# A change to a kernel

A Trainium2 kernel in Tile for eight cores. Each change is traced through the code before it is run; then its result is given, and at the end why.

## The inputs

From the reference program:

~~~python
kernel_name = 'mk_seq_postln_d1_jaxref_r4_88f30e'
~~~

The reference program's inputs, by name, type and shape, before any split over the cores:

~~~text
L0_attn_x: bfloat16 [16, 512, 256]
L0_attn_qkv_w: bfloat16 [768, 256]
L0_attn_proj_w: bfloat16 [256, 256]
L0_attn_proj_b: bfloat16 [256]
L0_attn_slopes: bfloat16 [16]
L0_ffn_routing_W: bfloat16 [8, 256]
L0_ffn_expert_bias: bfloat16 [8]
L0_ffn_sW1: bfloat16 [256, 128]
L0_ffn_sb1: bfloat16 [128]
L0_ffn_sW2: bfloat16 [128, 256]
L0_ffn_sb2: bfloat16 [256]
L0_ffn_rW1: bfloat16 [8, 256, 128]
L0_ffn_rb1: bfloat16 [8, 128]
L0_ffn_rW2: bfloat16 [8, 128, 256]
L0_ffn_rb2: bfloat16 [8, 256]
~~~

## The kernel

This version passes the check below.

~~~python
import math
import ml_dtypes
import numpy as np
from concourse import bass, mybir
from concourse.bass import MemoryType
BF = mybir.dt.bfloat16
F32 = mybir.dt.float32
ACT = mybir.ActivationFunctionType
ALU = mybir.AluOpType
AX = mybir.AxisListType
EXP_SET = "natural_log_exp_and_others"
SILU_SET = "silu_and_others"
GROUPS = [(0, 6), (6, 5), (11, 5)]
GROUP_OF = [g for g, (_, n) in enumerate(GROUPS) for _ in range(n)]
KR = 96
def input_shard_spec():
    return {"L0_attn_x": (("core_a", "core_b", "hbm"), None, None)}
def _constants():
    bf = ml_dtypes.bfloat16
    ident = np.eye(128, dtype=np.float32)
    perm = np.zeros((128, 128), np.float32)
    for j in range(128):
        base, d = j // 16 * 16, j % 16
        perm[base + (d + 8) % 16, j] = 1.0
    inv = (1.0 / 10000.0 ** (np.arange(0, 16, 2, dtype=np.float32) / np.float32(16))).astype(np.float32)
    ang = (np.arange(512, dtype=np.float32)[:, None] * inv[None, :]).astype(np.float32)
    sin = np.tile(np.sin(ang), (1, 2)).T
    cos = np.tile(np.cos(ang), (1, 2)).T
    sgn = np.where(np.arange(16) < 8, -1.0, 1.0)[:, None]
    cost = np.tile(cos, (8, 1))
    sint = np.tile(sin * sgn, (8, 1))
    dist = np.minimum(np.arange(128)[:, None] - np.arange(128)[None, :], 0).astype(np.float32)
    hmask = np.zeros((128, 16), np.float32)
    amask = np.zeros((128, 16), np.float32)
    amask[KR : KR + 11] = 1.0
    for g0, n in GROUPS:
        for i in range(n):
            hmask[i * 16 : i * 16 + 16, g0 + i] = 1.0
    k = np.arange(512)
    krow = np.zeros((32, 512), np.float32)
    krow[0] = k % 128
    krow[1] = k // 128 * 128
    krow[2:11] = 1.0
    qrow = np.zeros((32, 512), np.float32)
    qrow[0:2] = 1.0
    for i in range(9):
        qrow[2 + i] = -(2.0**i) * (k >> i & 1)
    pack = lambda *a: np.ascontiguousarray(np.concatenate(a, axis=1).astype(bf))
    ind = np.zeros((8, 4, 2, 256), np.float32)
    for e in range(8):
        ind[e, e // 2, e % 2, :] = 1.0
    return (
        pack(ident, perm),
        pack(cost, sint),
        pack(dist, hmask, amask),
        pack(krow, qrow),
        pack(ind.reshape(8, 2048)),
    )
def kernel(tc, ins, outs):
    nc = tc.nc
    x_in = ins["L0_attn_x"]
    out = outs[0]
    consts = [nc.inline_tensor(a, name=f"const{i}") for i, a in enumerate(_constants())]
    groups = [list(range(8))]
    with (
        tc.tile_pool(name="const", bufs=1) as cp,
        tc.tile_pool(name="big", bufs=1) as bp,
        tc.tile_pool(name="work", bufs=2) as wp,
        tc.tile_pool(name="dram", bufs=1, space=MemoryType.DRAM) as dp,
        tc.tile_pool(name="ppool", bufs=5) as pp,
        tc.tile_pool(name="ps", bufs=2, space=MemoryType.PSUM) as ps_s,
        tc.tile_pool(name="po", bufs=1, space=MemoryType.PSUM) as ps_o,
        tc.tile_pool(name="ph", bufs=2, space=MemoryType.PSUM) as ps_h,
        tc.tile_pool(name="py", bufs=1, space=MemoryType.PSUM) as ps_y,
        nc.allow_low_precision(reason="bf16 activations"),
        tc.manual_schedule(engines={mybir.EngineType.PE, mybir.EngineType.Activation}),
    ):
        idp = cp.tile([128, 256], BF, name="idp")
        nc.sync.dma_start(out=idp[:], in_=consts[0][:, :])
        ident, perm = idp[:, 0:128], idp[:, 128:256]
        xs = bp.tile([128, 8, 256], BF, name="xs")
        xv = x_in[:, :, :].flatten_outer_dims().rearrange("(t p) c -> p t c", p=128)
        nc.scalar.dma_start(out=xs[:, 0:4, :], in_=xv[:, 0:4, :])
        wn = bp.tile([128, 6, 256], BF, name="wn")
        wv = ins["L0_attn_qkv_w"][:, :].rearrange("(t p) c -> p t c", p=128)
        nc.sync.dma_start(out=wn[:, 0:4:2, :], in_=wv[:, 0:4:2, :])
        cst = cp.tile([128, 2, 512], BF, name="cst")
        nc.sync.dma_start(out=cst[:], in_=consts[1][:, :].rearrange("p (t n) -> p t n", t=2))
        nc.scalar.dma_start(out=wn[:, 4:6, :], in_=wv[:, 4:6, :])
        dm = cp.tile([128, 160], BF, name="dm")
        nc.sync.dma_start(out=dm[:], in_=consts[2][:, :])
        dist, hmask, amask = dm[:, 0:128], dm[:, 128:144], dm[:, 144:160]
        slb = cp.tile([128, 16], BF, name="slb")
        nc.scalar.dma_start(out=slb[:], in_=ins["L0_attn_slopes"][:].unsqueeze(0).to_broadcast([128, 16]))
        nc.sync.dma_start(out=wn[:, 1:4:2, :], in_=wv[:, 1:4:2, :])
        kt = bp.tile([128, 2, 2, 3, 512], BF, name="kt")
        qg = bp.tile([128, 2, 3, 512], BF, name="qg")
        kq = consts[3][:, :].rearrange("r (t n) -> r t n", t=2)
        for b in range(2):
            nc.gpsimd.dma_start(out=kt[KR:128, 1, b, :, :], in_=kq[:, 0:1, :].to_broadcast([32, 3, 512]))
            nc.gpsimd.dma_start(out=qg[KR:128, b, :, :], in_=kq[:, 1:2, :].to_broadcast([32, 3, 512]))
        nc.sync.dma_start(out=xs[:, 4:8, :], in_=xv[:, 4:8, :])
        pwn = bp.tile([128, 2, 256], BF, name="pwn")
        nc.sync.dma_start(out=pwn[:], in_=ins["L0_attn_proj_w"][:, :].rearrange("(t p) c -> p t c", p=128))
        pbb = bp.tile([128, 256], BF, name="pbb")
        nc.sync.dma_start(out=pbb[:], in_=ins["L0_attn_proj_b"][:].unsqueeze(0).to_broadcast([128, 256]))
        rwn = cp.tile([8, 256], BF, name="rwn")
        nc.sync.dma_start(out=rwn[:], in_=ins["L0_ffn_routing_W"][:, :])
        ebb = cp.tile([128, 8], BF, name="ebb")
        nc.sync.dma_start(out=ebb[:], in_=ins["L0_ffn_expert_bias"][:].unsqueeze(0).to_broadcast([128, 8]))
        w1 = bp.tile([128, 9, 2, 128], BF, name="w1")
        for e in range(8):
            nc.sync.dma_start(out=w1[:, e, :, :], in_=ins["L0_ffn_rW1"][e, :, :].rearrange("(t p) h -> p t h", p=128))
        nc.sync.dma_start(out=w1[:, 8, :, :], in_=ins["L0_ffn_sW1"][:, :].rearrange("(t p) h -> p t h", p=128))
        w2 = bp.tile([128, 9, 256], BF, name="w2")
        nc.sync.dma_start(out=w2[:, 0:8, :], in_=ins["L0_ffn_rW2"][:, :, :].rearrange("e h d -> h e d"))
        nc.sync.dma_start(out=w2[:, 8, :], in_=ins["L0_ffn_sW2"][:, :])
        ind = cp.tile([8, 4, 512], BF, name="ind")
        nc.sync.dma_start(out=ind[:], in_=consts[4][:, :].rearrange("e (a n) -> e a n", a=4))
        b1n = cp.tile([9, 128], BF, name="b1n")
        nc.sync.dma_start(out=b1n[0:8, :], in_=ins["L0_ffn_rb1"][:, :])
        nc.sync.dma_start(out=b1n[8:9, :], in_=ins["L0_ffn_sb1"][:].unsqueeze(0))
        b2 = cp.tile([9, 256], BF, name="b2")
        nc.sync.dma_start(out=b2[0:8, :], in_=ins["L0_ffn_rb2"][:, :])
        nc.sync.dma_start(out=b2[8:9, :], in_=ins["L0_ffn_sb2"][:].unsqueeze(0))
        nc.scalar.preload_act_table_set(EXP_SET)
        qm = bp.tile([128, 16, 1024], BF, name="qm")
        U32 = mybir.dt.uint32
        warm = cp.tile([128, 512], BF, name="warm")
        nc.vector.memset(warm[:], 0.0)
        for b in range(2):
            nc.gpsimd.memset(kt[KR:128, 0, b, :, :].bitcast(U32), 0)
            nc.gpsimd.memset(kt[64:KR, :, b, 1:3, :].bitcast(U32), 0)
            nc.gpsimd.memset(qg[64:KR, b, 1:3, :].bitcast(U32), 0)
        sl8 = cp.tile([128, 16], F32, name="sl8")
        nc.vector.tensor_scalar(sl8[:], slb[:], 8.0, None, op0=ALU.mult)
        sv = cp.tile([128, 16], F32, name="sv")
        nc.vector.scalar_tensor_tensor(sv[:], slb[:], 32.0, amask, op0=ALU.mult, op1=ALU.mult)
        nc.vector.tensor_add(sv[:], sv[:], hmask)
        edec = bp.tile([128, 16, 128], BF, name="edec")
        vt = bp.tile([128, 8, 16, 17], BF, name="vt")
        nc.vector.memset(vt[:, :, :, 16:17], 1.0)
        cT = bp.tile([9, 4, 256], BF, name="cT")
        nc.vector.memset(cT[:], 1.0)
        wT = bp.tile([128, 2, 4, 256], BF, name="wT")
        xT = bp.tile([128, 2, 2, 512], BF, name="xT")
        vpT = bp.tile([128, 2, 2, 256], BF, name="vpT")
        wps = ps_h.tile([128, 512], F32, name="h")
        for i in range(9):
            nc.tensor.matmul(wps[:], lhsT=warm[:, 0:128], rhs=warm[:], start=True, stop=True)
        def xpose8(dst, srcs, engine, pool=None, name="s"):
            t = (pool or ps_s).tile([128, 1024], BF, name=name)
            for i, (src, idm) in enumerate(srcs):
                nc.tensor.transpose(t[:, i * 128 : (i + 1) * 128], src, idm)
            for i, d in enumerate(dst):
                e = engine if engine != "both" else ("act" if i % 2 == 0 else "dve")
                w = 1024 // len(dst)
                src = t[:, i * w : (i + 1) * w]
                if len(d.shape) == 3:
                    src = src.rearrange("p (a n) -> p a n", a=d.shape[1])
                if e == "act":
                    nc.scalar.copy(d, src)
                else:
                    nc.vector.tensor_copy(d, src)
        def cchunk(t, cc):
            return t[:, cc * 128 : (cc + 1) * 128]
        def w_pose(half, engine, **kw):
            srcs = []
            for cc in range(2):
                for t in (half, 2 + half):
                    for idm in (ident, perm):
                        srcs.append((cchunk(wn[:, t, :], cc), idm))
            xpose8([wT[:, cc, :, half * 128 : half * 128 + 128] for cc in range(2)], srcs, engine, **kw)
        def x_pose(b, engine, **kw):
            srcs = [(cchunk(xs[:, b * 4 + t, :], cc), ident) for cc in range(2) for t in range(4)]
            xpose8([xT[:, b, cc, :] for cc in range(2)], srcs, engine, **kw)
        def vp_pose(engine, **kw):
            srcs = []
            for w, base in ((wn, 4), (pwn, 0)):
                for cc in range(2):
                    for t in range(2):
                        srcs.append((cchunk(w[:, base + t, :], cc), ident))
            xpose8([vpT[:, a, :, :].rearrange("p c n -> p (c n)") for a in range(2)], srcs, engine, **kw)
        x_pose(0, "both")
        w_pose(0, "both")
        def rope(b, g, which, pool, lo=0, hi=512):
            g0, n = GROUPS[g]
            R = n * 16
            w = hi - lo
            tmp = wp.tile([128, 2, 512], BF, name="ropetmp")
            parts = None
            if pool == "s":
                t = ps_s.tile([128, 2, 512], F32, name="s")
                parts = [t[0:R, r, 0:w] for r in range(2)]
            for r in range(2):
                dst = parts[r] if parts else ps_h.tile([128, 512], F32, name="h")[0:R, 0:w]
                for cc in range(2):
                    nc.tensor.matmul(
                        dst,
                        lhsT=wT[:, cc, which * 2 + r, g0 * 16 : g0 * 16 + R],
                        rhs=xT[:, b, cc, lo:hi],
                        start=cc == 0,
                        stop=cc == 1,
                    )
                if not parts:
                    nc.vector.tensor_mul(tmp[0:R, r, 0:w], dst, cst[0:R, r, lo:hi])
                    yield
            if parts:
                nc.vector.tensor_mul(tmp[0:R, :, 0:w], t[0:R, :, 0:w], cst[0:R, :, lo:hi])
            a0, a1 = tmp[0:R, 0, 0:w], tmp[0:R, 1, 0:w]
            if which == 1:
                nc.vector.tensor_add(kt[0:R, 0, b, g, lo:hi], a0, a1)
                if parts:
                    nc.vector.tensor_add(kt[0:R, 1, b, g, lo:hi], a0, a1)
                else:
                    nc.gpsimd.tensor_copy(kt[0:R, 1, b, g, lo:hi], kt[0:R, 0, b, g, lo:hi])
            else:
                nc.vector.tensor_add(qg[0:R, b, g, lo:hi], a0, a1)
            yield
        def qmask(b, h, lo=0, hi=512):
            nc.vector.tensor_scalar(
                qm[:, h, b * 512 + lo : b * 512 + hi],
                qg[:, b, GROUP_OF[h], lo:hi],
                sv[:, h : h + 1],
                None,
                op0=ALU.mult,
            )
        def group(b, g, pool="h"):
            yield from rope(b, g, 1, pool)
            yield from rope(b, g, 0, pool)
            g0, n = GROUPS[g]
            for h in range(g0, g0 + n):
                qmask(b, h)
                if (h - g0) % 2:
                    yield
            yield
        def vproj(b, pair):
            t = ps_h.tile([128, 2, 256], F32, name="h")
            for i in range(2):
                tok = pair * 2 + i
                for cc in range(2):
                    nc.tensor.matmul(
                        t[:, i, :],
                        lhsT=xT[:, b, cc, tok * 128 : tok * 128 + 128],
                        rhs=vpT[:, 0, cc, :],
                        start=cc == 0,
                        stop=cc == 1,
                    )
            nc.vector.tensor_copy(
                vt[:, b * 4 + pair * 2 : b * 4 + pair * 2 + 2, :, 0:16],
                t[:].rearrange("p t (h d) -> p t h d", h=16),
            )
            yield
        def run(gen):
            for _ in gen:
                pass
        run(rope(0, 0, 1, "s"))
        run(rope(0, 0, 0, "s", 0, 256))
        for h in range(2):
            qmask(0, h, 0, 256)
        for h in range(16):
            nc.scalar.activation(edec[:, h, :], dist, ACT.Exp, scale=sl8[:, h : h + 1])
        done = set()
        def startup():
            for h in range(2, 6):
                qmask(0, h, 0, 256)
            done.add(("q", 0, 0, 0))
            yield
            vp_pose("dve", pool=ps_h, name="h")
            yield from vproj(0, 0)
            yield from vproj(0, 1)
            done.add(("v", 0))
            w_pose(1, "dve", pool=ps_h, name="h")
            for g in range(1, 3):
                yield from group(0, g)
                done.add(("q", 0, 0, g))
                done.add(("q", 0, 2, g))
            yield from rope(0, 0, 0, "h", 256, 512)
            for h in range(6):
                qmask(0, h, 256, 512)
                if h % 2:
                    yield
            done.add(("q", 0, 2, 0))
            x_pose(1, "dve", pool=ps_h, name="h")
            yield
            yield from small_pose()
            done.add("small")
            yield from vproj(1, 0)
            yield from vproj(1, 1)
            done.add(("v", 1))
            for g in range(3):
                yield from group(1, g)
                done.add(("q", 1, 0, g))
                done.add(("q", 1, 2, g))
        prep = startup()
        def need(key):
            while key not in done:
                next(prep, None)
        xb = bp.tile([128, 8, 256], BF, name="xb")
        for t in range(8):
            nc.gpsimd.tensor_add(xb[:, t, :], xs[:, t, :], pbb[:])
        rwT = cp.tile([128, 2, 8], BF, name="rwT")
        b1T = cp.tile([128, 9], F32, name="b1T")
        def small_pose():
            t = ps_h.tile([128, 512], BF, name="h")
            for cc in range(2):
                nc.tensor.transpose(t[:, cc * 8 : cc * 8 + 8], cchunk(rwn[:], cc), ident[0:8, 0:8])
            nc.tensor.transpose(t[:, 16:25], b1n[:], ident[0:9, 0:9])
            nc.vector.tensor_copy(rwT[:], t[:, 0:16].rearrange("p (c e) -> p c e", c=2))
            nc.vector.tensor_copy(b1T[:], t[:, 16:25])
            yield
        units = [(b, j) for b in range(2) for j in (0, 2)]
        p_tiles = {}
        pv_tiles = {}
        o_tiles = {}
        def scores(n):
            u, h = divmod(n, 16)
            b, j0 = units[u]
            g = GROUP_OF[h]
            q0 = b * 512 + j0 * 128
            s = ps_s.tile([128, 4, 256], F32, name="s")
            for kb in range(4):
                def mm(biased, c0, c1):
                    nc.tensor.matmul(
                        s[:, kb, c0:c1],
                        lhsT=kt[:, biased, b, g, kb * 128 : kb * 128 + 128],
                        rhs=qm[:, h, q0 + c0 : q0 + c1],
                        start=True,
                        stop=True,
                    )
                if kb < j0:
                    mm(1, 0, 256)
                elif kb == j0:
                    mm(0, 0, 128)
                    mm(1, 128, 256)
                else:
                    mm(0, 0, 256)
            p = pp.tile([128, 1280], BF, name="p")
            nc.scalar.activation(p[:, 0:1024], s[:].rearrange("p k q -> p (k q)"), ACT.Exp, scale=0.25)
            d = p[:, j0 * 256 : j0 * 256 + 768].rearrange("p (a n) -> p a n", a=2)[:, :, 0:128]
            nc.gpsimd.tensor_mul(d, d, edec[:, h, :].unsqueeze(1).to_broadcast([128, 2, 128]))
            p_tiles[n] = p
        def pv(n):
            u, h = divmod(n, 16)
            b, j0 = units[u]
            p = p_tiles.pop(n)
            hb, hi = divmod(h, 8)
            if hi == 0:
                pv_tiles[u] = ps_o.tile([128, 2, 8, 17], F32, name="o")
            o = pv_tiles[u]
            for jq in range(2):
                for kb in range(4):
                    nc.tensor.matmul(
                        o[:, jq, hi, :],
                        lhsT=p[:, kb * 256 + jq * 128 : kb * 256 + jq * 128 + 128],
                        rhs=vt[:, b * 4 + kb, h, :],
                        start=kb == 0,
                        stop=kb == 3,
                    )
            if hi == 7:
                if hb == 0:
                    o_tiles[u] = wp.tile([128, 2, 256], BF, name="osb")
                r = wp.tile([128, 2, 8], F32, name="rsum")
                nc.vector.reciprocal(r[:], o[:, :, :, 16])
                nc.vector.tensor_mul(
                    o_tiles[u][:, :, hb * 128 : hb * 128 + 128].rearrange("p j (h d) -> p j h d", h=8),
                    o[:, :, :, 0:16],
                    r[:].unsqueeze(3).to_broadcast([128, 2, 8, 16]),
                )
        st = {}
        eps = cp.tile([128, 1], F32, name="eps")
        nc.vector.memset(eps[:], 1e-5)
        def layernorm_stats(y, tag):
            mv = wp.tile([128, 2, 2], F32, name="mv" + tag)
            for t in range(2):
                stats = wp.tile([128, 6], F32, name="bst" + tag)
                nc.vector.bn_stats(stats[:], y[:, t, :])
                nc.vector.bn_aggr(mv[:, t, :], stats[:])
            return mv
        def layernorm_rstd(mv, tag):
            rstd = wp.tile([128, 2], F32, name="rstd" + tag)
            nc.scalar.activation(rstd[:], mv[:, :, 1], ACT.Ln, bias=eps[:])
            nc.scalar.activation(rstd[:], rstd[:], ACT.Exp, scale=-0.5)
            return rstd
        def layernorm_apply(dst, y, mv, rstd):
            for t in range(2):
                nc.vector.tensor_scalar(
                    dst[:, t, :], y[:, t, :], mv[:, t, 0:1], rstd[:, t : t + 1], op0=ALU.subtract, op1=ALU.mult
                )
        def post(u, tail=False):
            b, j0 = units[u]
            t0 = b * 4 + j0
            osb = o_tiles[u]
            ot = ps_h.tile([128, 2, 256], BF, name="h")
            for cc in range(2):
                for t in range(2):
                    nc.tensor.transpose(ot[:, cc, t * 128 : t * 128 + 128], cchunk(osb[:, t, :], cc), ident)
            osT = wp.tile([128, 2, 256], BF, name="osT")
            nc.vector.tensor_copy(osT[:], ot[:])
            yield
            y = ps_y.tile([128, 2, 256], F32, name="y")
            nc.tensor.matmul(y[:], lhsT=ident, rhs=xb[:, t0 : t0 + 2, :], start=True, stop=False)
            for t in range(2):
                for cc in range(2):
                    nc.tensor.matmul(
                        y[:, t, :],
                        lhsT=osT[:, cc, t * 128 : t * 128 + 128],
                        rhs=vpT[:, 1, cc, :],
                        start=False,
                        stop=t == 1 and cc == 1,
                    )
            mv = layernorm_stats(y, "a")
            yield
            rstd = layernorm_rstd(mv, "a")
            x1 = wp.tile([128, 2, 256], BF, name="x1")
            layernorm_apply(x1, y, mv, rstd)
            yield
            xt = ps_h.tile([128, 2, 256], BF, name="h")
            for cc in range(2):
                for t in range(2):
                    nc.tensor.transpose(xt[:, cc, t * 128 : t * 128 + 128], cchunk(x1[:, t, :], cc), ident)
            x1T = wp.tile([128, 2, 256], BF, name="x1T")
            nc.vector.tensor_copy(x1T[:], xt[:])
            yield
            lg_ps = ps_h.tile([128, 2, 8], F32, name="h")
            for t in range(2):
                for cc in range(2):
                    nc.tensor.matmul(
                        lg_ps[:, t, :],
                        lhsT=x1T[:, cc, t * 128 : t * 128 + 128],
                        rhs=rwT[:, cc, :],
                        start=cc == 0,
                        stop=cc == 1,
                    )
            lg = wp.tile([128, 2, 8], F32, name="lg")
            nc.vector.tensor_add(lg[:], lg_ps[:], ebb[:].unsqueeze(1).to_broadcast([128, 2, 8]))
            ab = wp.tile([128, 2, 8], F32, name="ab")
            nc.vector.scalar_tensor_tensor(ab[:], lg[:], -1.0, lg[:], op0=ALU.mult, op1=ALU.min)
            yield
            sp = wp.tile([128, 2, 8], F32, name="sp")
            nc.scalar.activation(sp[:], ab[:], ACT.Exp)
            nc.scalar.activation(sp[:], sp[:], ACT.Ln, bias=1.0)
            nc.vector.scalar_tensor_tensor(sp[:], lg[:], 0.0, sp[:], op0=ALU.max, op1=ALU.add)
            yield
            av = wp.tile([128, 2, 8], F32, name="av")
            nc.scalar.activation(av[:], sp[:], ACT.Ln)
            nc.scalar.activation(av[:], av[:], ACT.Exp, scale=0.5)
            cw = wp.tile([128, 2, 8], BF, name="cw")
            for t in range(2):
                mx = wp.tile([128, 8], F32, name="mx")
                nc.vector.max(mx[:], lg[:, t, :])
                nc.vector.scalar_tensor_tensor(
                    cw[:, t, :], lg[:, t, :], mx[:, 1:2], av[:, t, :], op0=ALU.is_ge, op1=ALU.mult
                )
            yield
            hs = wp.tile([128, 9, 256], BF, name="hs")
            g = wp.tile([128, 8, 256], BF, name="g")
            cwb = wp.tile([128, 8, 256], BF, name="cwb")
            wide = {}
            def hidden(half):
                wide[half] = t = ps_s.tile([128, 4, 256], F32, name="s")
                for pair in range(2):
                    nc.tensor.matmul(
                        t[:, pair * 2 : pair * 2 + 2, :],
                        lhsT=b1n[0:8, :],
                        rhs=ind[:, half * 2 + pair, :],
                        start=True,
                        stop=False,
                    )
                    for i in range(2):
                        for cc in range(2):
                            nc.tensor.matmul(
                                t[:, pair * 2 + i, :],
                                lhsT=w1[:, half * 4 + pair * 2 + i, cc, :],
                                rhs=x1T[:, cc, :],
                                start=False,
                                stop=i == 1 and cc == 1,
                            )
            def hidden_shared():
                wide[2] = t = ps_h.tile([128, 256], F32, name="h")
                for cc in range(2):
                    nc.tensor.matmul(t[:], lhsT=w1[:, 8, cc, :], rhs=x1T[:, cc, :], start=cc == 0, stop=cc == 1)
            def silu(half):
                if half == 2:
                    nc.scalar.activation(hs[:, 8, :], wide[2][:], ACT.Silu, bias=b1T[:, 8:9])
                else:
                    nc.scalar.activation(
                        hs[:, half * 4 : half * 4 + 4, :].rearrange("p e n -> p (e n)"),
                        wide[half][:].rearrange("p e n -> p (e n)"),
                        ACT.Silu,
                    )
            def weigh(half, weights):
                nc.vector.tensor_mul(g[:, half * 4 : half * 4 + 4, :], hs[:, half * 4 : half * 4 + 4, :], weights)
            def second(e):
                for t in range(2):
                    nc.tensor.matmul(
                        y[:, t, :],
                        lhsT=(g[:, e, :] if e < 8 else hs[:, 8, :])[:, t * 128 : t * 128 + 128],
                        rhs=w2[:, e, :],
                        start=False,
                        stop=e == 7 and t == 1,
                    )
            if tail:
                hidden(0)
                hidden(1)
                hidden_shared()
            ct_ps = ps_h.tile([8, 256], BF, name="h")
            for t in range(2):
                nc.tensor.transpose(ct_ps[:, t * 128 : t * 128 + 128], cw[:, t, :], ident)
            nc.vector.tensor_copy(cT[0:8, u, :], ct_ps[:])
            if not tail:
                cd = dp.tile([8, 256], BF, name=f"cd{u}")
                nc.sync.dma_start(out=cd[:], in_=cT[0:8, u, :])
                nc.sync.dma_start(
                    out=cwb[:].rearrange("p e n -> p (e n)"),
                    in_=cd[:].flatten().unsqueeze(0).to_broadcast([128, 2048]),
                )
                yield
                hidden(0)
                hidden(1)
                hidden_shared()
            nc.scalar.preload_act_table_set(SILU_SET)
            silu(0)
            silu(1)
            silu(2)
            nc.scalar.preload_act_table_set(EXP_SET)
            yield
            y = ps_y.tile([128, 2, 256], F32, name="y")
            nc.tensor.matmul(y[:], lhsT=ident, rhs=x1[:], start=True, stop=False)
            for t in range(2):
                nc.tensor.matmul(
                    y[:, t, :], lhsT=cT[:, u, t * 128 : t * 128 + 128], rhs=b2[:], start=False, stop=False
                )
            yield
            if tail:
                for half in range(2):
                    t = ps_s.tile([128, 4, 256], F32, name="s")
                    for e in range(4):
                        for k in range(2):
                            nc.tensor.matmul(
                                t[:, e, k * 128 : k * 128 + 128],
                                lhsT=cw[:, k, half * 4 + e : half * 4 + e + 1].to_broadcast([128, 128]),
                                rhs=ident,
                                start=True,
                                stop=True,
                            )
                    weigh(half, t[:])
            else:
                weigh(0, cwb[:, 0:4, :])
                weigh(1, cwb[:, 4:8, :])
                yield
            for i, e in enumerate([8, 0, 1, 2, 3, 4, 5, 6, 7]):
                second(e)
                if i % 3 == 2:
                    yield
            mv = layernorm_stats(y, "b")
            yield
            rstd = layernorm_rstd(mv, "b")
            res = wp.tile([128, 2, 256], BF, name="res")
            layernorm_apply(res, y, mv, rstd)
            every = bp.tile([128, 8, 512], BF, name=f"every{u}")
            with tc.collective(replica_groups=groups, shared_outs=[every[:]], sems=1) as cc:
                (recv,) = cc.sems
                inc = cc.remote_dma_broadcast_einops(
                    every[:],
                    res[:].rearrange("p t c -> p (t c)"),
                    remote_sem=recv,
                    repeat="R p f -> S p R f",
                )
                cc.wait_inc(recv, inc, acquire=[every[:]])
            for t in range(2):
                ov = out[:, :, :].rearrange("(r b) (j p) c -> b j p r c", b=2, p=128)[b, j0 + t]
                nc.sync.dma_start(out=ov, in_=every[:, :, t * 256 : t * 256 + 256])
            yield
        def chain(*gens):
            for g in gens:
                yield from g
        fillers = []
        LAG = 2
        N = 64
        for n in range(N):
            u, h = divmod(n, 16)
            b, j0 = units[u]
            if u and h == LAG:
                need("small")
                fillers.append(post(u - 1))
            if n >= 2:
                need(("q", b, j0, GROUP_OF[h]))
            scores(n)
            next(prep, None)
            for f in list(fillers):
                if next(f, "end") == "end":
                    fillers.remove(f)
            if n >= LAG:
                need(("v", units[(n - LAG) // 16][0]))
                pv(n - LAG)
        for n in range(N - LAG, N):
            pv(n)
        for f in fillers:
            run(f)
        run(post(3, True))
~~~

## The check

Each version is built for the chip and then run in the instruction-level simulator with its race detector on. The run must end, and the outputs must be finite and agree with the reference within bounds. A version can fail by a data race, a semaphore race, a deadlock, NaN or inf, wrong values, a read of memory that it has not written, or a refusal by the build. The simulator fills memory that was never written with NaN and refuses most reads of bytes that still belong to an earlier tile. Tile gives a tile its slot at its first write; tiles of one tag take their slots in the order in which the code first writes them, while other ready work may be reordered; a deadlock over slots is found when the kernel is built.

## Change 1, to the kernel above

~~~diff
--- before.py
+++ after.py
@@ -115,8 +115,8 @@
         w2 = bp.tile([128, 9, 256], BF, name="w2")
         nc.sync.dma_start(out=w2[:, 0:8, :], in_=ins["L0_ffn_rW2"][:, :, :].rearrange("e h d -> h e d"))
         nc.sync.dma_start(out=w2[:, 8, :], in_=ins["L0_ffn_sW2"][:, :])
-        ind = cp.tile([8, 4, 512], BF, name="ind")
-        nc.sync.dma_start(out=ind[:], in_=consts[4][:, :].rearrange("e (a n) -> e a n", a=4))
+        ind = cp.tile([8, 8, 256], BF, name="ind")
+        nc.sync.dma_start(out=ind[:], in_=consts[4][:, :].rearrange("e (a n) -> e a n", a=8))
         b1n = cp.tile([9, 128], BF, name="b1n")
         nc.sync.dma_start(out=b1n[0:8, :], in_=ins["L0_ffn_rb1"][:, :])
         nc.sync.dma_start(out=b1n[8:9, :], in_=ins["L0_ffn_sb1"][:].unsqueeze(0))
@@ -140,8 +140,6 @@
         edec = bp.tile([128, 16, 128], BF, name="edec")
         vt = bp.tile([128, 8, 16, 17], BF, name="vt")
         nc.vector.memset(vt[:, :, :, 16:17], 1.0)
-        cT = bp.tile([9, 4, 256], BF, name="cT")
-        nc.vector.memset(cT[:], 1.0)
         wT = bp.tile([128, 2, 4, 256], BF, name="wT")
         xT = bp.tile([128, 2, 2, 512], BF, name="xT")
         vpT = bp.tile([128, 2, 2, 256], BF, name="vpT")
@@ -295,7 +293,8 @@
         prep = startup()
         def need(key):
             while key not in done:
-                next(prep, None)
+                stopped = next(prep, "end") == "end"
+                assert key in done or not stopped, key
         xb = bp.tile([128, 8, 256], BF, name="xb")
         for t in range(8):
             nc.gpsimd.tensor_add(xb[:, t, :], xs[:, t, :], pbb[:])
@@ -309,121 +308,139 @@
             nc.vector.tensor_copy(rwT[:], t[:, 0:16].rearrange("p (c e) -> p c e", c=2))
             nc.vector.tensor_copy(b1T[:], t[:, 16:25])
             yield
-        units = [(b, j) for b in range(2) for j in (0, 2)]
+        units = [(0, 0, 2), (0, 2, 2), (1, 0, 2), (1, 2, 1), (1, 3, 1)]
+        tiles = []
+        for u, (_, _, w) in enumerate(units):
+            hw = 2 // w
+            tiles += [(u, h) for h in range(0, 16, hw)]
         p_tiles = {}
         pv_tiles = {}
         o_tiles = {}
         def scores(n):
-            u, h = divmod(n, 16)
-            b, j0 = units[u]
-            g = GROUP_OF[h]
+            u, h0 = tiles[n]
+            b, j0, w = units[u]
             q0 = b * 512 + j0 * 128
-            s = ps_s.tile([128, 4, 256], F32, name="s")
-            for kb in range(4):
-                def mm(biased, c0, c1):
-                    nc.tensor.matmul(
-                        s[:, kb, c0:c1],
-                        lhsT=kt[:, biased, b, g, kb * 128 : kb * 128 + 128],
-                        rhs=qm[:, h, q0 + c0 : q0 + c1],
-                        start=True,
-                        stop=True,
-                    )
-                if kb < j0:
-                    mm(1, 0, 256)
-                elif kb == j0:
-                    mm(0, 0, 128)
-                    mm(1, 128, 256)
-                else:
-                    mm(0, 0, 256)
-            p = pp.tile([128, 1280], BF, name="p")
-            nc.scalar.activation(p[:, 0:1024], s[:].rearrange("p k q -> p (k q)"), ACT.Exp, scale=0.25)
-            d = p[:, j0 * 256 : j0 * 256 + 768].rearrange("p (a n) -> p a n", a=2)[:, :, 0:128]
-            nc.gpsimd.tensor_mul(d, d, edec[:, h, :].unsqueeze(1).to_broadcast([128, 2, 128]))
+            W = w * 128
+            s = ps_s.tile([128, 2 // w, 4, W], F32, name="s")
+            for i in range(2 // w):
+                h = h0 + i
+                g = GROUP_OF[h]
+                for kb in range(4):
+                    def mm(biased, c0, c1):
+                        nc.tensor.matmul(
+                            s[:, i, kb, c0:c1],
+                            lhsT=kt[:, biased, b, g, kb * 128 : kb * 128 + 128],
+                            rhs=qm[:, h, q0 + c0 : q0 + c1],
+                            start=True,
+                            stop=True,
+                        )
+                    if kb < j0:
+                        mm(1, 0, W)
+                    elif kb == j0:
+                        mm(0, 0, 128)
+                        if w == 2:
+                            mm(1, 128, 256)
+                    else:
+                        mm(0, 0, W)
+            p = pp.tile([128, 1408], BF, name="p")
+            nc.scalar.activation(p[:, 0:1024], s[:].rearrange("p i k q -> p (i k q)"), ACT.Exp, scale=0.25)
+            if w == 2:
+                d = p[:, j0 * 256 : j0 * 256 + 768].rearrange("p (a n) -> p a n", a=2)[:, :, 0:128]
+                nc.gpsimd.tensor_mul(d, d, edec[:, h0, :].unsqueeze(1).to_broadcast([128, 2, 128]))
+            else:
+                d = p[:, j0 * 128 : j0 * 128 + 1024].rearrange("p (a n) -> p a n", a=2)[:, :, 0:128]
+                nc.gpsimd.tensor_mul(d, d, edec[:, h0 : h0 + 2, :])
             p_tiles[n] = p
         def pv(n):
-            u, h = divmod(n, 16)
-            b, j0 = units[u]
+            u, h0 = tiles[n]
+            b, j0, w = units[u]
+            W = w * 128
             p = p_tiles.pop(n)
-            hb, hi = divmod(h, 8)
-            if hi == 0:
-                pv_tiles[u] = ps_o.tile([128, 2, 8, 17], F32, name="o")
-            o = pv_tiles[u]
-            for jq in range(2):
-                for kb in range(4):
-                    nc.tensor.matmul(
-                        o[:, jq, hi, :],
-                        lhsT=p[:, kb * 256 + jq * 128 : kb * 256 + jq * 128 + 128],
-                        rhs=vt[:, b * 4 + kb, h, :],
-                        start=kb == 0,
-                        stop=kb == 3,
+            for i in range(2 // w):
+                h = h0 + i
+                hb, hi = divmod(h, 8)
+                if hi == 0:
+                    pv_tiles[u] = ps_o.tile([128, w, 8, 17], F32, name="o")
+                o = pv_tiles[u]
+                for jq in range(w):
+                    for kb in range(4):
+                        c = (i * 4 + kb) * W + jq * 128
+                        nc.tensor.matmul(
+                            o[:, jq, hi, :],
+                            lhsT=p[:, c : c + 128],
+                            rhs=vt[:, b * 4 + kb, h, :],
+                            start=kb == 0,
+                            stop=kb == 3,
+                        )
+                if hi == 7:
+                    if hb == 0:
+                        o_tiles[u] = wp.tile([128, w, 256], BF, name="osb")
+                    r = wp.tile([128, w, 8], F32, name="rsum")
+                    nc.vector.reciprocal(r[:], o[:, :, :, 16])
+                    nc.vector.tensor_mul(
+                        o_tiles[u][:, :, hb * 128 : hb * 128 + 128].rearrange("p j (h d) -> p j h d", h=8),
+                        o[:, :, :, 0:16],
+                        r[:].unsqueeze(3).to_broadcast([128, w, 8, 16]),
                     )
-            if hi == 7:
-                if hb == 0:
-                    o_tiles[u] = wp.tile([128, 2, 256], BF, name="osb")
-                r = wp.tile([128, 2, 8], F32, name="rsum")
-                nc.vector.reciprocal(r[:], o[:, :, :, 16])
-                nc.vector.tensor_mul(
-                    o_tiles[u][:, :, hb * 128 : hb * 128 + 128].rearrange("p j (h d) -> p j h d", h=8),
-                    o[:, :, :, 0:16],
-                    r[:].unsqueeze(3).to_broadcast([128, 2, 8, 16]),
-                )
-        st = {}
         eps = cp.tile([128, 1], F32, name="eps")
         nc.vector.memset(eps[:], 1e-5)
-        def layernorm_stats(y, tag):
-            mv = wp.tile([128, 2, 2], F32, name="mv" + tag)
-            for t in range(2):
+        def layernorm_stats(y, w, tag):
+            mv = wp.tile([128, w, 2], F32, name="mv" + tag)
+            for t in range(w):
                 stats = wp.tile([128, 6], F32, name="bst" + tag)
                 nc.vector.bn_stats(stats[:], y[:, t, :])
                 nc.vector.bn_aggr(mv[:, t, :], stats[:])
             return mv
-        def layernorm_rstd(mv, tag):
-            rstd = wp.tile([128, 2], F32, name="rstd" + tag)
+        def layernorm_rstd(mv, w, tag):
+            rstd = wp.tile([128, w], F32, name="rstd" + tag)
             nc.scalar.activation(rstd[:], mv[:, :, 1], ACT.Ln, bias=eps[:])
             nc.scalar.activation(rstd[:], rstd[:], ACT.Exp, scale=-0.5)
             return rstd
-        def layernorm_apply(dst, y, mv, rstd):
-            for t in range(2):
+        def layernorm_apply(dst, y, mv, rstd, w):
+            for t in range(w):
                 nc.vector.tensor_scalar(
                     dst[:, t, :], y[:, t, :], mv[:, t, 0:1], rstd[:, t : t + 1], op0=ALU.subtract, op1=ALU.mult
                 )
         def post(u, tail=False):
-            b, j0 = units[u]
+            b, j0, w = units[u]
+            W = w * 128
             t0 = b * 4 + j0
+            ybank, yname = (ps_o, "o") if tail else (ps_y, "y")
             osb = o_tiles[u]
-            ot = ps_h.tile([128, 2, 256], BF, name="h")
+            ot = ps_h.tile([128, 2, W], BF, name="h")
             for cc in range(2):
-                for t in range(2):
+                for t in range(w):
                     nc.tensor.transpose(ot[:, cc, t * 128 : t * 128 + 128], cchunk(osb[:, t, :], cc), ident)
-            osT = wp.tile([128, 2, 256], BF, name="osT")
+            osT = wp.tile([128, 2, W], BF, name="osT")
             nc.vector.tensor_copy(osT[:], ot[:])
-            yield
-            y = ps_y.tile([128, 2, 256], F32, name="y")
-            nc.tensor.matmul(y[:], lhsT=ident, rhs=xb[:, t0 : t0 + 2, :], start=True, stop=False)
-            for t in range(2):
+            yield W * 2
+            y = ybank.tile([128, w, 256], F32, name=yname)
+            for t in range(w):
                 for cc in range(2):
                     nc.tensor.matmul(
                         y[:, t, :],
                         lhsT=osT[:, cc, t * 128 : t * 128 + 128],
                         rhs=vpT[:, 1, cc, :],
-                        start=False,
-                        stop=t == 1 and cc == 1,
+                        start=cc == 0,
+                        stop=cc == 1,
                     )
-            mv = layernorm_stats(y, "a")
-            yield
-            rstd = layernorm_rstd(mv, "a")
-            x1 = wp.tile([128, 2, 256], BF, name="x1")
-            layernorm_apply(x1, y, mv, rstd)
-            yield
-            xt = ps_h.tile([128, 2, 256], BF, name="h")
+            ya = wp.tile([128, w, 256], F32, name="ya")
+            nc.vector.tensor_add(ya[:], y[:], xb[:, t0 : t0 + w, :])
+            mv = layernorm_stats(ya, w, "a")
+            yield W * 4
+            rstd = layernorm_rstd(mv, w, "a")
+            x1 = wp.tile([128, w, 256], BF, name="x1")
+            layernorm_apply(x1, ya, mv, rstd, w)
+            yield 0
+            xt = ps_h.tile([128, 2, W], BF, name="h")
             for cc in range(2):
-                for t in range(2):
+                for t in range(w):
                     nc.tensor.transpose(xt[:, cc, t * 128 : t * 128 + 128], cchunk(x1[:, t, :], cc), ident)
-            x1T = wp.tile([128, 2, 256], BF, name="x1T")
+            x1T = wp.tile([128, 2, W], BF, name="x1T")
             nc.vector.tensor_copy(x1T[:], xt[:])
-            yield
-            lg_ps = ps_h.tile([128, 2, 8], F32, name="h")
-            for t in range(2):
+            yield W * 2
+            lg_ps = ps_h.tile([128, w, 8], F32, name="h")
+            for t in range(w):
                 for cc in range(2):
                     nc.tensor.matmul(
                         lg_ps[:, t, :],
@@ -432,133 +449,137 @@
                         start=cc == 0,
                         stop=cc == 1,
                     )
-            lg = wp.tile([128, 2, 8], F32, name="lg")
-            nc.vector.tensor_add(lg[:], lg_ps[:], ebb[:].unsqueeze(1).to_broadcast([128, 2, 8]))
-            ab = wp.tile([128, 2, 8], F32, name="ab")
+            lg = wp.tile([128, w, 8], F32, name="lg")
+            nc.vector.tensor_add(lg[:], lg_ps[:], ebb[:].unsqueeze(1).to_broadcast([128, w, 8]))
+            ab = wp.tile([128, w, 8], F32, name="ab")
             nc.vector.scalar_tensor_tensor(ab[:], lg[:], -1.0, lg[:], op0=ALU.mult, op1=ALU.min)
-            yield
-            sp = wp.tile([128, 2, 8], F32, name="sp")
+            yield 100
+            sp = wp.tile([128, w, 8], F32, name="sp")
             nc.scalar.activation(sp[:], ab[:], ACT.Exp)
             nc.scalar.activation(sp[:], sp[:], ACT.Ln, bias=1.0)
             nc.vector.scalar_tensor_tensor(sp[:], lg[:], 0.0, sp[:], op0=ALU.max, op1=ALU.add)
-            yield
-            av = wp.tile([128, 2, 8], F32, name="av")
+            yield 0
+            av = wp.tile([128, w, 8], F32, name="av")
             nc.scalar.activation(av[:], sp[:], ACT.Ln)
             nc.scalar.activation(av[:], av[:], ACT.Exp, scale=0.5)
-            cw = wp.tile([128, 2, 8], BF, name="cw")
-            for t in range(2):
+            cw = wp.tile([128, w, 8], BF, name="cw")
+            for t in range(w):
                 mx = wp.tile([128, 8], F32, name="mx")
                 nc.vector.max(mx[:], lg[:, t, :])
                 nc.vector.scalar_tensor_tensor(
                     cw[:, t, :], lg[:, t, :], mx[:, 1:2], av[:, t, :], op0=ALU.is_ge, op1=ALU.mult
                 )
-            yield
-            hs = wp.tile([128, 9, 256], BF, name="hs")
-            g = wp.tile([128, 8, 256], BF, name="g")
-            cwb = wp.tile([128, 8, 256], BF, name="cwb")
+            yield 0
+            E = 1024 // W
+            hs = wp.tile([128, 9, W], BF, name="hs")
+            g = wp.tile([128, 8, W], BF, name="g")
+            cwb = wp.tile([128, 8, W], BF, name="cwb")
             wide = {}
-            def hidden(half):
-                wide[half] = t = ps_s.tile([128, 4, 256], F32, name="s")
-                for pair in range(2):
+            def hidden(part):
+                wide[part] = t = ps_s.tile([128, E, W], F32, name="s")
+                per = E // 2
+                for bank in range(2):
+                    e0 = part * E + bank * per
                     nc.tensor.matmul(
-                        t[:, pair * 2 : pair * 2 + 2, :],
+                        t[:, bank * per : bank * per + per, :],
                         lhsT=b1n[0:8, :],
-                        rhs=ind[:, half * 2 + pair, :],
+                        rhs=ind[:, e0 : e0 + per, 0:W],
                         start=True,
                         stop=False,
                     )
-                    for i in range(2):
+                    for i in range(per):
                         for cc in range(2):
                             nc.tensor.matmul(
-                                t[:, pair * 2 + i, :],
-                                lhsT=w1[:, half * 4 + pair * 2 + i, cc, :],
+                                t[:, bank * per + i, :],
+                                lhsT=w1[:, e0 + i, cc, :],
                                 rhs=x1T[:, cc, :],
                                 start=False,
-                                stop=i == 1 and cc == 1,
+                                stop=i == per - 1 and cc == 1,
                             )
             def hidden_shared():
-                wide[2] = t = ps_h.tile([128, 256], F32, name="h")
+                wide["s"] = t = ps_h.tile([128, W], F32, name="h")
                 for cc in range(2):
                     nc.tensor.matmul(t[:], lhsT=w1[:, 8, cc, :], rhs=x1T[:, cc, :], start=cc == 0, stop=cc == 1)
-            def silu(half):
-                if half == 2:
-                    nc.scalar.activation(hs[:, 8, :], wide[2][:], ACT.Silu, bias=b1T[:, 8:9])
-                else:
-                    nc.scalar.activation(
-                        hs[:, half * 4 : half * 4 + 4, :].rearrange("p e n -> p (e n)"),
-                        wide[half][:].rearrange("p e n -> p (e n)"),
-                        ACT.Silu,
-                    )
-            def weigh(half, weights):
-                nc.vector.tensor_mul(g[:, half * 4 : half * 4 + 4, :], hs[:, half * 4 : half * 4 + 4, :], weights)
+            def silu(part):
+                nc.scalar.activation(
+                    hs[:, part * E : part * E + E, :].rearrange("p e n -> p (e n)"),
+                    wide[part][:].rearrange("p e n -> p (e n)"),
+                    ACT.Silu,
+                )
+            def weigh(part, weights):
+                nc.vector.tensor_mul(g[:, part * E : part * E + E, :], hs[:, part * E : part * E + E, :], weights)
             def second(e):
-                for t in range(2):
+                for t in range(w):
                     nc.tensor.matmul(
                         y[:, t, :],
                         lhsT=(g[:, e, :] if e < 8 else hs[:, 8, :])[:, t * 128 : t * 128 + 128],
                         rhs=w2[:, e, :],
                         start=False,
-                        stop=e == 7 and t == 1,
+                        stop=e == 7 and t == w - 1,
                     )
+            parts = range(8 // E)
             if tail:
-                hidden(0)
-                hidden(1)
+                for part in parts:
+                    hidden(part)
                 hidden_shared()
-            ct_ps = ps_h.tile([8, 256], BF, name="h")
-            for t in range(2):
+            ct_ps = ps_h.tile([8, W], BF, name="h")
+            for t in range(w):
                 nc.tensor.transpose(ct_ps[:, t * 128 : t * 128 + 128], cw[:, t, :], ident)
-            nc.vector.tensor_copy(cT[0:8, u, :], ct_ps[:])
+            cT = wp.tile([9, W], BF, name="cT")
+            nc.vector.memset(cT[:], 1.0)
+            nc.vector.tensor_copy(cT[0:8, :], ct_ps[:])
             if not tail:
-                cd = dp.tile([8, 256], BF, name=f"cd{u}")
-                nc.sync.dma_start(out=cd[:], in_=cT[0:8, u, :])
+                cd = dp.tile([8, W], BF, name=f"cd{u}")
+                nc.sync.dma_start(out=cd[:], in_=cT[0:8, :])
                 nc.sync.dma_start(
                     out=cwb[:].rearrange("p e n -> p (e n)"),
-                    in_=cd[:].flatten().unsqueeze(0).to_broadcast([128, 2048]),
+                    in_=cd[:].flatten().unsqueeze(0).to_broadcast([128, 8 * W]),
                 )
-                yield
-                hidden(0)
-                hidden(1)
+                yield W
+                for part in parts:
+                    hidden(part)
                 hidden_shared()
             nc.scalar.preload_act_table_set(SILU_SET)
-            silu(0)
-            silu(1)
-            silu(2)
+            for part in parts:
+                silu(part)
+            nc.scalar.activation(hs[:, 8, :], wide["s"][:], ACT.Silu, bias=b1T[:, 8:9])
             nc.scalar.preload_act_table_set(EXP_SET)
-            yield
-            y = ps_y.tile([128, 2, 256], F32, name="y")
+            yield W * 18 + 2048
+            y = ybank.tile([128, w, 256], F32, name=yname)
             nc.tensor.matmul(y[:], lhsT=ident, rhs=x1[:], start=True, stop=False)
-            for t in range(2):
+            for t in range(w):
                 nc.tensor.matmul(
-                    y[:, t, :], lhsT=cT[:, u, t * 128 : t * 128 + 128], rhs=b2[:], start=False, stop=False
+                    y[:, t, :], lhsT=cT[:, t * 128 : t * 128 + 128], rhs=b2[:], start=False, stop=False
                 )
-            yield
+            yield W * 4
             if tail:
-                for half in range(2):
-                    t = ps_s.tile([128, 4, 256], F32, name="s")
-                    for e in range(4):
-                        for k in range(2):
+                for part in parts:
+                    t = ps_s.tile([128, E, W], F32, name="s")
+                    for e in range(E):
+                        for k in range(w):
                             nc.tensor.matmul(
                                 t[:, e, k * 128 : k * 128 + 128],
-                                lhsT=cw[:, k, half * 4 + e : half * 4 + e + 1].to_broadcast([128, 128]),
+                                lhsT=cw[:, k, part * E + e : part * E + e + 1].to_broadcast([128, 128]),
                                 rhs=ident,
                                 start=True,
                                 stop=True,
                             )
-                    weigh(half, t[:])
+                    weigh(part, t[:])
             else:
-                weigh(0, cwb[:, 0:4, :])
-                weigh(1, cwb[:, 4:8, :])
-                yield
+                for part in parts:
+                    weigh(part, cwb[:, part * E : part * E + E, :])
+                yield 0
+            step = 3 if w == 1 else 2
             for i, e in enumerate([8, 0, 1, 2, 3, 4, 5, 6, 7]):
                 second(e)
-                if i % 3 == 2:
-                    yield
-            mv = layernorm_stats(y, "b")
-            yield
-            rstd = layernorm_rstd(mv, "b")
-            res = wp.tile([128, 2, 256], BF, name="res")
-            layernorm_apply(res, y, mv, rstd)
-            every = bp.tile([128, 8, 512], BF, name=f"every{u}")
+                if i % step == step - 1:
+                    yield step * w * 256
+            mv = layernorm_stats(y, w, "b")
+            yield 0
+            rstd = layernorm_rstd(mv, w, "b")
+            res = wp.tile([128, w, 256], BF, name="res")
+            layernorm_apply(res, y, mv, rstd, w)
+            every = bp.tile([128, 8, w * 256], BF, name=f"every{u}")
             with tc.collective(replica_groups=groups, shared_outs=[every[:]], sems=1) as cc:
                 (recv,) = cc.sems
                 inc = cc.remote_dma_broadcast_einops(
@@ -568,34 +589,41 @@
                     repeat="R p f -> S p R f",
                 )
                 cc.wait_inc(recv, inc, acquire=[every[:]])
-            for t in range(2):
+            for t in range(w):
                 ov = out[:, :, :].rearrange("(r b) (j p) c -> b j p r c", b=2, p=128)[b, j0 + t]
                 nc.sync.dma_start(out=ov, in_=every[:, :, t * 256 : t * 256 + 256])
-            yield
-        def chain(*gens):
-            for g in gens:
-                yield from g
-        fillers = []
+            yield 0
         LAG = 2
-        N = 64
+        N = len(tiles)
+        posts = []
+        waiting = []
+        def advance(gen):
+            return next(gen, None)
         for n in range(N):
-            u, h = divmod(n, 16)
-            b, j0 = units[u]
-            if u and h == LAG:
+            u, h = tiles[n]
+            b, j0, w = units[u]
+            if u and tiles[n - LAG][0] == u and tiles[n - LAG][1] == 0:
                 need("small")
-                fillers.append(post(u - 1))
+                waiting.append(post(u - 1))
             if n >= 2:
-                need(("q", b, j0, GROUP_OF[h]))
+                need(("q", b, min(j0, 2), GROUP_OF[h + 2 // w - 1]))
             scores(n)
-            next(prep, None)
-            for f in list(fillers):
+            advance(prep)
+            if not posts and waiting:
+                posts.append(waiting.pop(0))
+            for f in list(posts):
                 if next(f, "end") == "end":
-                    fillers.remove(f)
+                    posts.remove(f)
             if n >= LAG:
-                need(("v", units[(n - LAG) // 16][0]))
+                need(("v", units[tiles[n - LAG][0]][0]))
                 pv(n - LAG)
         for n in range(N - LAG, N):
             pv(n)
-        for f in fillers:
+        rest = posts + waiting
+        for f in rest[:-1]:
             run(f)
-        run(post(3, True))
+        last = post(len(units) - 1, True)
+        rest = rest[-1:]
+        live = [last] + rest
+        while live:
+            live = [f for f in live if next(f, "end") != "end"]
~~~

### Trace

1. Hunks in order.
 - `ind` becomes `[8, 8, 256]`, same 4096 B, DMA view `a=8`.
 - The `cT` big-pool tile and its memset go.
 - `need` asserts that the generator has not stopped.
 - `units` gains widths; unit (1,2) splits into two of width 1; `tiles` lists (u, h0).
 - `scores`/`pv` take `w`; tags `s`, `p` (1408 columns), `o`, `osb`, `rsum`.
 - Layernorm helpers take `w`; `post` uses `W`, a `ybank`, a new F32 `ya`, and a `wp` tile `cT`.
 - `hidden`, `silu`, `weigh` are generalised by `E`; `second`, `every{u}` and the output loop by `w`.
 - The driver runs one post at a time, then interleaves the last two.

2. Tile list. Units 0 to 2 give 16 tiles each (0-47), unit 3 gives 48-55 and unit 4 gives 56-63, so N=64. First trips: n=0 and n=1, u=0, h0=0 and h0=1, needing heads 0 and 1 only, which `qmask(0, h, 0, 256)` prepared. For n≥2 the key is `("q", b, min(j0, 2), ...)`; j0=3 maps to 2, and `("q", 1, 2, g)` is added by `startup`. With w=1 the pair h0=10 spans groups 1 and 2; the key names group 2, and group 1 is added before it. Generator yields are None or numbers, so comparison with "end" is safe, and every key is added before exhaustion.

3. Scores, width 1. `s` is `[128, 2, 4, 128]` F32, 4096 B; each i fills 512 fp32, exactly one bank. j0=3: kb 0-2 run `mm(1, 0, 128)`, kb 3 runs `mm(0, 0, 128)`, with q0 = 512+384 and end 1024, inside `qm`. All 1024 columns are written before the Exp. The diagonal sits at i*512 + j0*128. The slice `p[:, 384:1408]` split by 2 gives starts 384 and 896, widths 128; 896 = 512+384. It ends at exactly 1408, and the unwritten columns 1024-1407 are dropped by `[:, :, 0:128]`. For w=2, j0=2: starts 512 and 896, the diagonal blocks kb=2 second-half-free and kb=3 at 768+128. `edec[:, h0 : h0 + 2, :]` matches i. The multiply is GpSimd on SBUF, a legal memory.

4. PV. c = (i*4+kb)*W + jq*128; last for w=1 is 7*128 = 896, ending 1024. h0 is even, so hi=0 falls at i=0 and hi=7 at i=1; `o` is 544 B. Groups in `o` open one after another; the next `start` clears only bits, and the Trainium skill's PSUM page says data stays. Finished columns survive.

5. `osb` has two slots: can unit 4 want one while 2 and 3 hold both? A width-2 post needs 17 yields: 11 up to the weights, 4 in `second` with step 2, then 2; the 18th call ends. post(0) enters at n=18 and ends at n=35; post(1) starts at 36 and ends at 53; post(2) starts at 54 and transposes its `osb` there. Unit 4 first writes `osb` in pv(59) at n=61. Unit 3 writes in pv(51) at n=53, long after post(1) read unit 1's. No cycle on the ordered PE queue.

6. The end. At n=63 post(2) has had ten calls; post(3) waits. `rest[:-1]` finishes post(2), then `last` (unit 4) and post(3) alternate. `o_tiles[4]` is complete after pv(63). Their y tiles use `ps_o` and `ps_y`, one slot each; the first y of either is read by the `ya` add before its second y is written, and unit 4's `o` was read by its normalising multiply. Long-lived `wp` tags (`x1`, `x1T`, `cw`, `hs`, `cT`) hold one tile per live post, two slots in all; post(2) no longer holds any.

7. PSUM tags across yields: does a suspended post keep an `h` or `s` slot? `ot`, `xt`, `ct_ps` are copied before their yield; `lg_ps` is added before its yield. In the tail `hidden`, `hidden_shared` and the silu calls lie in one chunk, since the yield between is under `if not tail`. The tail's weight tile is read by `weigh` in its own chunk. With w=1 there is one `s` tile at a time. Nothing is held across.

8. `hidden` values. The flat constant has ones for row e at columns e*256 to e*256+255, so the new view is one at `ind[e, e, :]`. w=2: E=4, per=2, e0 = 0, 2, 4, 6. w=1: E=8, per=4, e0 = 0 and 4, and `ind[:, e0:e0+4, 0:128]` gives 512 columns, one bank. The bias matmul with start sets every bit there; the w1 matmuls then add. `hs`, `g`, `cwb` slices cover all eight experts, and slot 8 is written by the shared Silu.

9. First y and `ya`. Per t, cc=0 starts and cc=1 adds; t=1's clear leaves t=0's finished data. The vector add has one PSUM input and one SBUF input, F32 output, which is legal. `xb` was written for all t. The residual previously entering by identity matmul now enters in fp32. `x1` is written from `ya`. In the second y the identity matmul covers all w*256 columns before the adds.

10. `cT`: memset of all nine rows, then rows 0-7 copied; row 8 stays 1.0, pairing with `b2` row 8. It is the same tile at one name, so the copy follows the memset. `cd` is `[8, W]`, and the broadcast of 8*W matches `cwb`.

11. Collectives: five instead of four, each with its own `every{u}`; `res` is 256 columns for w=1 and `every` is `[128, 8, 256]`. The tail reaches its collective on its 14th call, post(3) on its 16th, the same on every core. Output indices j=2 and j=3 for b=1 are each written once. How `sems=1` semaphores are allotted is not printed; the code gives each collective its own context.

12. Space: `p` grows 1280 B, `ya` adds 4096 B, `cT` shrinks by about 1 KiB, and `every` stays at 32768 B in total. The whole comes to roughly 190 KiB against the 208 KiB the Trainium skill's SBUF page gives. PSUM: 4+1+2+1 = 8 banks, unchanged.

13. No fault stands. The riskiest access is the interleaved tail, two posts sharing two-slot tags; it is closed by `ybank, yname = (ps_o, "o") if tail else (ps_y, "y")` together with the chunks that free `h` and `s` before each yield. Residual doubt lies in the unprinted collective semaphores. The forecast is a pass.

Verdict before the run: it passes the check (chance of passing: 84 in 100).

### Result

The version passed the check.

## Why change 1 passed

A near version deadlocked:

~~~text
concourse.bass_interp.DeadlockException: Deadlock detected!
Tile y_2269 (needed by I-2270, InstMatmult from kernel.py::548) is waiting for a slot of tag 'y' (without tag= or offset=, a tile's tag is its name) of pool 'py' (bufs=1); all of that tag's slots are held by y_2227.
If the tiles on a line above must be live at the same time, raise bufs= for their tag or give some of them another tag.
Core 0, ins I-2271, InstMatmult from kernel.py::550 deadlocked waiting for instruction I-2270, InstMatmult from kernel.py::548 to start in instruction I-2271
[cut]
~~~

From that version to this one:

~~~diff
--- before.py
+++ after.py
@@ -406,4 +406,5 @@
             W = w * 128
             t0 = b * 4 + j0
+            ybank, yname = (ps_o, "o") if tail else (ps_y, "y")
             osb = o_tiles[u]
             ot = ps_h.tile([128, 2, W], BF, name="h")
@@ -414,5 +415,5 @@
             nc.vector.tensor_copy(osT[:], ot[:])
             yield W * 2
-            y = ps_y.tile([128, w, 256], F32, name="y")
+            y = ybank.tile([128, w, 256], F32, name=yname)
             for t in range(w):
                 for cc in range(2):
@@ -545,5 +546,5 @@
             nc.scalar.preload_act_table_set(EXP_SET)
             yield W * 18 + 2048
-            y = ps_y.tile([128, w, 256], F32, name="y")
+            y = ybank.tile([128, w, 256], F32, name=yname)
             nc.tensor.matmul(y[:], lhsT=ident, rhs=x1[:], start=True, stop=False)
             for t in range(w):
~~~

The easiest place to break is the ending, where `live = [last] + rest` steps unit 4's post and post(3) in turn. A post's second `y` is opened by the identity matmul with `stop=False` and stays live through every `second(e)`, across several yields.

Both posts start fresh here. Unit 4's post opens its second `y` on call 9 and its `second` calls fill calls 10 to 12. Post(3), which has the extra `if not tail` yield, opens its second `y` on call 10. So the two accumulators are alive together. `ps_y` has `bufs=1`, and PE is listed in `tc.manual_schedule`, so its order is the code's.

The near version put both tiles in `ps_y`. Its message says `y_2269` waits for the slot held by `y_2227`; the last hunk puts line 548 at the identity matmul of a second `y`, and by the call counts above these are post(3)'s and unit 4's second tiles. Unit 4's remaining `second` matmuls stood behind post(3)'s identity matmul in PE order, so the slot could not be freed.

`ybank, yname = (ps_o, "o") if tail else (ps_y, "y")`, with `ybank` used for the second `y`, gives unit 4's post the `o` slot, idle after the last `pv` and its normalising multiply. The deciding rule, that a tag holds only `bufs` live tiles, comes from the message. In the kernel before the change, `run(post(3, True))` ran alone after the fillers.

The trace in hindsight. The forecast was right. Step 6 decided it: "Their y tiles use `ps_o` and `ps_y`, one slot each", with the alternation of the last two posts, and step 13 named the same line. It did not spell out that the two second accumulators overlap, at unit 4's call 9 to 14, where `layernorm_apply` last reads it, and post(3)'s call 10 onward, but the closing line is the right one. Step 11 rested partly on the unprinted allotment of `sems=1`; the pass settles that doubt for the simulator only, and behaviour on a chip is not run.

To carry over. When two generators that each hold a PSUM accumulator across yields are newly interleaved, count the calls on which each opens and last uses it, and check that the tag has a slot for each under the fixed PE order.
